# A change to a kernel

A Trainium2 kernel in Tile for eight cores. Each change is traced through the code before it is run; then its result is given, and at the end why.

## The inputs

From the reference program:

~~~python
kernel_name = 'mk_prb_d2_jaxref_r8_179cee'
~~~

The reference program's inputs, by name, type and shape, before any split over the cores:

~~~text
L0_attn_x: bfloat16 [4, 1024, 128]
L0_attn_w_kv_down: bfloat16 [128, 128]
L0_attn_w_kv_up: bfloat16 [128, 2048]
L0_attn_w_q: bfloat16 [128, 1024]
L0_attn_w_out: bfloat16 [1024, 128]
L0_ffn_w_gate: bfloat16 [352, 128]
L0_ffn_w_up: bfloat16 [352, 128]
L0_ffn_w_down: bfloat16 [128, 352]
L1_attn_wq: bfloat16 [128, 128]
L1_attn_bq: bfloat16 [128]
L1_attn_wk: bfloat16 [128, 128]
L1_attn_bk: bfloat16 [128]
L1_attn_wv: bfloat16 [128, 128]
L1_attn_bv: bfloat16 [128]
L1_attn_wo: bfloat16 [128, 128]
L1_attn_bo: bfloat16 [128]
L1_attn_rel_bias: bfloat16 [32, 16]
L1_ffn_W1: bfloat16 [512, 128]
L1_ffn_b1: bfloat16 [512]
L1_ffn_W2: bfloat16 [128, 512]
L1_ffn_b2: bfloat16 [128]
~~~

## The kernel

This version passes the check below. Parts that the changes do not touch are left out, as marked.

~~~python
import numpy as np
from concourse import bass, mybir
from concourse.libnrt import (
    PhysicalAddress,
    get_dma_mask_from_physical,
    logical_to_physical_core_id,
    TRN2_NUM_CORES_PER_NODE as NODE,
)
AF = mybir.ActivationFunctionType
ALU = mybir.AluOpType
AX = mybir.AxisListType
F32, F16, BF, U32, I32 = (mybir.dt.float32, mybir.dt.float16, mybir.dt.bfloat16, mybir.dt.uint32, mybir.dt.int32)
GROUPS = [list(range(8))]
NEG = -1.0e30
S8 = float(np.sqrt(8.0))
EXPMASK = 0x7F800000
SHIFT = 25.0
RC_HI, RC_LO = 1e27, 1e-35
def input_shard_spec():
    b = ("core_a", "core_b")
    return {
        "L0_attn_x": (b, None, None),
        "L0_attn_w_q": (None, "hbm"),
        "L0_attn_w_out": ("hbm", None),
        "L0_ffn_w_gate": ("hbm", None),
        "L0_ffn_w_up": ("hbm", None),
        "L0_ffn_w_down": (None, "hbm"),
    }
def _phys(arm, rank):
    base = arm.logical - arm.logical % 8
    return logical_to_physical_core_id((base + rank) % NODE, arm.node_id_4, trn_type="TRN2")
def _route(arm, dst_rank):
    pd = _phys(arm, dst_rank)
    return dict(
        dma_engine_mask=get_dma_mask_from_physical(arm.pa.phys % NODE, pd),
        pid=PhysicalAddress.from_phys(pd).pnc,
        routing_id=arm.pa.rid,
    )
def _n_engines(arm, src, dst):
    return bin(get_dma_mask_from_physical(_phys(arm, src), _phys(arm, dst))).count("1")
def _buckets():
    r = np.arange(-127, 257)
    n = r
    nf = np.maximum(n, 1).astype(np.float32)
    large = 16 + (np.log(nf / np.float32(16)) / np.float32(np.log(8.0)) * np.float32(16)).astype(np.int32)
    large = np.minimum(large, 31)
    return np.maximum(np.where(n < 16, n, large), 0)
def kernel(tc, ins, outs):
    nc = tc.nc
    out = outs[0]
    mm = nc.tensor.matmul
    V, A, G = nc.vector, nc.scalar, nc.gpsimd
    import ml_dtypes
    eye = np.eye(128)
    kk, qq = np.meshgrid(np.arange(128), np.arange(128), indexing="ij")
    mT = np.where(kk > qq, NEG, 0.0)
    c_f32 = nc.inline_tensor(eye.astype(np.float32), name="c_eye32")
    c_f16 = nc.inline_tensor(eye.astype(np.float16), name="c_eye16")
    fl = eye[::-1]
    c_flip = nc.inline_tensor(np.concatenate([fl, np.roll(fl, 64, 0)], 1).astype(np.float16), name="c_flip")
    c_bf = nc.inline_tensor(np.concatenate([eye, mT, mT.T, np.roll(eye, 64, 0), np.roll(mT, 64, 0)], 1).astype(ml_dtypes.bfloat16), name="c_bf")
    sel = np.zeros((128, 8, 128))
    for p in range(2):
        for h in range(8):
            sel[64 * p + h, h, :] = 1.0
    c_sel = nc.inline_tensor(sel.astype(np.float16), name="c_sel")
    bk = _buckets()
    oh = (np.arange(32)[:, None] == bk[None, :]).astype(np.float32)
    oh[31, :] -= 1.0
    c_oh = nc.inline_tensor(oh.astype(ml_dtypes.bfloat16), name="c_oh")
    qL = np.zeros((5, 4, 4, 32))
    kL = np.zeros((5, 4, 4, 32))
    kL[0, :, :, 8] = 1.0
    for r in range(4):
        qL[1 + r, :, :, 9 + r] = S8
    qR = np.zeros((2, 5, 512))
    kR = np.zeros((5, 1024))
    qR[:, 0] = 1.0
    kR[0] = 1.0
    for r in range(3):
        qR[:, 1 + r, : 128 * (r + 1)] = 1.0
        kR[1 + r, 128 * (r + 1) : 128 * (r + 2)] = 1.0
    qR[0, 4] = 1.0
    kR[4, 512:] = 1.0
    c_qL = nc.inline_tensor(qL.reshape(5, 512).astype(np.float16), name="c_qL")
    c_kL = nc.inline_tensor(kL.reshape(5, 512).astype(np.float16), name="c_kL")
    c_qR = nc.inline_tensor(qR.reshape(10, 512).astype(np.float16), name="c_qR")
    c_kR = nc.inline_tensor(kR.astype(np.float16), name="c_kR")
    vm = np.zeros((128, 2), np.float32)
    for v in range(2):
        vm[(np.arange(128) // 32) % 2 == v, v] = 1.0 / S8
    c_vm = nc.inline_tensor(vm, name="c_vm")
    hf = np.zeros((2, 128, 1), np.float32)
    hf[1] = 1.0
    c_hf = nc.inline_tensor(hf.reshape(256, 1), name="c_hf")
    from contextlib import ExitStack
    with ExitStack() as es:
        cp = es.enter_context(tc.sbuf_pool(name="cp", bufs=1))
        wk2 = es.enter_context(tc.sbuf_pool(name="wk2", bufs=2))
        dr = es.enter_context(tc.tile_pool(name="dr", bufs=1, space=bass.MemoryType.DRAM))
        def T(shape, dt, name, tag=None):
            return cp.tile(shape, dt, name=name, tag=tag or name)
        wt = T([128, 512], BF, "wt")
        G.memset(wt[:], 0.0)
        epst = T([128, 1], F32, "epst")
        G.memset(epst[:], 1e-5)
        mhalf = T([128, 4], F32, "mhalf")
        G.memset(mhalf[:], -0.5)
        xb = T([128, 8, 128], BF, "xb")
        xsrc = ins["L0_attn_x"][:, :, :].rearrange("b (t p) c -> p (b t) c", p=128)
        nc.sync.dma_start(out=xb[:, 0, :], in_=xsrc[:, 0, :])
        id16 = T([128, 128], F16, "id16")
        nc.scalar.dma_start(out=id16[:], in_=c_f16[:, :])
        nc.sync.dma_start(out=xb[:, 1:4, :], in_=xsrc[:, 1:4, :])
        wkvd = T([128, 128], BF, "wkvd")
        nc.scalar.dma_start(out=wkvd[:], in_=ins["L0_attn_w_kv_down"][:, :])
        wq0 = T([128, 512], BF, "wq0")
        nc.scalar.dma_start(out=wq0[:], in_=ins["L0_attn_w_q"][:, :])
        pid_s = nc.sync.partition_id()
        h_s = pid_s % 2
        wkv = T([128, 2, 512], BF, "wkv")
        wsrc = ins["L0_attn_w_kv_up"]
        nc.sync.dma_start(out=wkv[:, 0, :], in_=wsrc[:, bass.ds(h_s * 512, 512)])
        cbf = T([128, 5, 128], BF, "cbf")
        nc.sync.dma_start(out=cbf[:], in_=c_bf[:, :].rearrange("p (a b) -> p a b", a=5))
        idbf, mskT, mskN = cbf[:, 0, :], cbf[:, 1, :], cbf[:, 2, :]
        nc.sync.dma_start(out=xb[:, 4:8, :], in_=xsrc[:, 4:8, :])
        pid_g = nc.gpsimd.partition_id()
        h_g = pid_g % 2
        id32 = T([128, 128], F32, "id32")
        nc.sync.dma_start(out=id32[:], in_=c_f32[:, :])
        nc.sync.dma_start(out=wkv[:, 1, :], in_=wsrc[:, bass.ds(h_s * 512 + 1024, 512)])
        csel = T([128, 8, 128], F16, "csel")
        nc.sync.dma_start(out=csel[:], in_=c_sel[:, :, :])
        wgu = T([88, 4, 128], BF, "wgu")
        nc.sync.dma_start(out=wgu[:, 0:2, :], in_=ins["L0_ffn_w_gate"][:, :].rearrange("(a p) c -> p a c", p=88))
        nc.sync.dma_start(out=wgu[:, 2:4, :], in_=ins["L0_ffn_w_up"][:, :].rearrange("(a p) c -> p a c", p=88))
        wdn = T([128, 176], BF, "wdn")
        nc.sync.dma_start(out=wdn[:], in_=ins["L0_ffn_w_down"][:, :])
        wo0 = T([128, 4, 128], BF, "wo0")
        nc.sync.dma_start(out=wo0[:], in_=ins["L0_attn_w_out"][:, :].rearrange("(c p) n -> p c n", p=128))
        wl1raw = {}
        for nm in ("wq", "wk", "wv", "wo"):
            wl1raw[nm] = T([128, 128], BF, "l1" + nm)
            nc.sync.dma_start(out=wl1raw[nm][:], in_=ins["L1_attn_" + nm][:, :])
        rb = T([32, 16], BF, "rb")
        nc.sync.dma_start(out=rb[:], in_=ins["L1_attn_rel_bias"][:, :])
        coh = T([32, 384], BF, "coh")
        nc.sync.dma_start(out=coh[:], in_=c_oh[:, :])
        flip = T([128, 2, 128], F16, "flip")
        nc.sync.dma_start(out=flip[:].rearrange("p a b -> p (a b)"), in_=c_flip[:, :])
        hfl = T([128, 1], F32, "hfl")
# ... lines 153 to 188 left out
        def l1_zeros():
            for t in (twq, twk, qLt, kLt, qRt, kRt, *mpad):
                G.memset(t[:], 0.0)
            nc.sync.dma_start(out=qLt[0:5].rearrange("r a b c -> r (a b c)"), in_=c_qL[:, :])
            nc.sync.dma_start(out=kLt[0:5].rearrange("r a b c -> r (a b c)"), in_=c_kL[:, :])
            nc.sync.dma_start(out=qRt[0:5], in_=c_qR[bass.ds(h_s * 5, 5), :])
            nc.sync.dma_start(out=kRt[0:5], in_=c_kR[:, :])
        def l1_ones():
            G.memset(v1[:], 0.0)
            G.memset(v1[:, :, :, 8:9], 1.0)
        def ln_mv(src, n, nm):
            st = T([128, n, 6], F32, nm + "st")
            mv = T([128, n, 2], F32, nm + "mv")
            for t in range(n):
                V.bn_stats(out=st[:, t, :], in_=src(t))
                V.bn_aggr(out=mv[:, t, :], in_=st[:, t, :])
            return mv
        def ln_eps(mv, n, nm):
            v = T([128, n], F32, nm + "v")
            V.tensor_scalar(out=v[:], in0=mv[:, :, 1], scalar1=1e-5, scalar2=None, op0=ALU.add)
            return v
        def ln_rs(mv, n, nm):
            r = T([128, n], F32, nm + "r")
            G.tensor_tensor(out=r[:], in0=ln_eps(mv, n, nm)[:], in1=mhalf[:, 0:n], op=ALU.pow)
            return r
        def quant(x3, P, nb, out3, nm):
            bc = lambda ap: ap.unsqueeze(2).to_broadcast([P, nb, 16])
            sc = T([P, nb], F32, nm + "sc")
            y = wk2.tile([P, nb, 16], F32, tag="qy", name=nm + "y")
            def scale():
                am = T([P, nb], F32, nm + "am")
                V.tensor_reduce(out=am[:], in_=x3, axis=AX.X, op=ALU.max, apply_absolute_value=True)
                V.tensor_scalar(out=sc[:], in0=am[:], scalar1=float(np.float32(1.0 / 6.0)), scalar2=1e-12, op0=ALU.mult, op1=ALU.max)
                rc = T([P, nb], F32, nm + "rc")
                V.tensor_scalar(out=rc[:], in0=sc[:], scalar1=1.0 + 2.0**-22, scalar2=None, op0=ALU.mult)
                V.reciprocal(rc[:], rc[:])
                G.tensor_tensor(out=y[:], in0=x3, in1=bc(rc[:]), op=ALU.mult)
            def round_():
                K = wk2.tile([P, nb, 16], F32, tag="qK", name=nm + "K")
                V.tensor_scalar(out=K[:].bitcast(U32), in0=y[:].bitcast(U32), scalar1=EXPMASK, scalar2=None, op0=ALU.bitwise_and)
                V.tensor_scalar(out=K[:], in0=K[:], scalar1=1.0, scalar2=1.5 * 2.0**22, op0=ALU.max, op1=ALU.mult)
                V.tensor_tensor(out=y[:], in0=y[:], in1=K[:], op=ALU.add)
                V.tensor_tensor(out=y[:], in0=y[:], in1=K[:], op=ALU.subtract)
                G.tensor_tensor(out=out3, in0=y[:], in1=bc(sc[:]), op=ALU.mult)
            return scale, round_
        blk = lambda i: slice(128 * i, 128 * i + 128)
        def warm(o):
            n = o.shape[-1]
            mm(o, wt[:, 0:128], wt[:, 0:n], start=True, stop=True)
        with tc.collective(replica_groups=GROUPS, shared_outs=[rx[:], gat[:]], sems=6) as cc:
# ... lines 239 to 242 left out
            def big(name):
                return ps0.tile([128, 1024], F32, tag="st", bufs=3, name=name)
            def small(name, dt=F32, tag="m"):
                return ps0.tile([128, 512 if dt == F32 else 1024], dt, tag=tag, bufs=1, name=name)
# ... lines 247 to 249 left out
            latT = T([128, 1024], F16, "latT")
            qT = T([128, 4, 1024], F16, "qT", "qT")
            kT = T([128, 4, 1024], F16, "kT", "kT")
            oT = T([128, 8, 512], F16, "oT")
            tx = T([128, 8, 128], F16, "tx")
# ... lines 255 to 258 left out
            def norm0(ts, mv, r):
                for i, t in enumerate(ts):
                    last = V.tensor_scalar(out=xn16[:, t, :], in0=xb[:, t, :], scalar1=mv[:, i, 0:1], scalar2=r[:, i : i + 1], op0=ALU.subtract, op1=ALU.mult)
                return last
            def norm32(ts, mv, r):
                for i, t in enumerate(ts):
                    G.tensor_scalar(out=xn[:, t, :], in0=xb[:, t, :], scalar1=mv[:, i, 0:1], scalar2=r[:, i : i + 1], op0=ALU.subtract, op1=ALU.mult)
            def copy(eng, out, in_):
                (V.tensor_copy if eng is V else A.copy)(out=out, in_=in_)
            def front_t(t0, n):
                pt = small("pxT", F16)
                for i in range(n):
                    nc.tensor.transpose(pt[:, blk(i)], xn16[:, t0 + i, :], id16[:])
                A.copy(out=xnT[:, toks(t0, n)], in_=pt[:, 0 : 128 * n])
            def front_l(t0, n, eng, pre=0):
                p = small("plat", tag="m" if n == 4 else "po")
                for _ in range(pre):
                    warm(p[:, 0:512])
                mm(p[:, 0 : 128 * n], wkvd[:], xnT[:, toks(t0, n)], start=True, stop=True)
                copy(eng, latT[:, toks(t0, n)], p[:, 0 : 128 * n])
            def front_qk(dst, wsb, src, t0, n, c0, eng, scale=None):
                w = 128 if n == 1 else 512
                m = 512 // w if n == 1 else 2
                p = big("pqk")
                for d in range(m):
                    mm(p[:, w * d : w * d + 128 * n], wsb[:, blk(c0 + d)], src[:, toks(t0, n)], start=True, stop=True)
                o, i = dst[:, c0 : c0 + m, toks(t0, n)], p[:, 0 : w * m].rearrange("p (c n) -> p c n", c=m)[:, :, 0 : 128 * n]
                if scale:
                    A.mul(o, i, scale)
                else:
                    copy(eng, o, i)
            front_q = lambda t0, n, c0: front_qk(qT, wq0, xnT, t0, n, c0, A, 0.125)
            front_k = lambda t0, n, c0, eng: front_qk(kT, wkv[:, 0], latT, t0, n, c0, eng)
            def front_v(t, eng):
                p = big("pv")
                for d in range(2):
                    mm(p[:, half(d)], latT[:, blk(t + d)], wkv[:, 1, :], start=True, stop=True)
                copy(eng, v0[:, t : t + 2, :, 0:64], p[:].rearrange("p (t h d) -> p t h d", t=2, h=8))
            def rows(par):
                return slice(64 * par, 64 * par + 64)
            def normalise(j, po, par, hs):
                V.reciprocal(rcs[:, j, 4 * par : 4 * par + 4], po[:, :, 64])
                V.tensor_tensor(out=o16s[j][:].rearrange("p a b d -> p (a b) d")[:, hs, :], in0=po[:, :, 0:64], in1=rcs[:, j, 4 * par : 4 * par + 4].unsqueeze(2).to_broadcast([128, 4, 64]), op=ALU.mult)
            o16s = {}
            def true_banks(j, par):
                hs = [2 * c + par for c in range(4)]
                off = [(h, i) for h in hs for i in range(j)]
                return [[(h, j) for h in hs]] + [off[4 * b : 4 * b + 4] for b in range(len(off) // 4)]
            def true_max(j):
                mp = wk2.tile([128, 8, 8], F32, tag="mp", name="mp")
                for b in range(j + 1):
                    for par in range(2):
                        bl = true_banks(j, par)[b]
                        tl = big("s")
                        if b == 0:
                            mm(tl[:, 0:512], idbf, mskN.unsqueeze(1).to_broadcast([128, 4, 128]), start=True, stop=False)
                        for n, (h, i) in enumerate(bl):
                            mm(tl[:, blk(n)], qT[rows(par), h // 2, blk(j)], kT[rows(par), h // 2, blk(i)], start=(b > 0 and n == 0), stop=(n == 3))
                        t3 = tl[:, 0:512].rearrange("p (n k) -> p n k", n=4)
                        if b == 0:
                            V.tensor_reduce(out=mp[:, par::2, j], in_=t3, axis=AX.X, op=ALU.max)
                        else:
                            for n, (h, i) in enumerate(bl):
                                V.tensor_reduce(out=mp[:, h, i : i + 1], in_=tl[:, blk(n)], axis=AX.X, op=ALU.max)
                mg = mneg[j % 2]
                V.tensor_reduce(out=mg[:, 0:8], in_=mp[:, :, 0 : j + 1], axis=AX.X, op=ALU.max, negate=True)
                V.tensor_copy(mg[:, 64:72], mg[:, 0:8])
                return mg
            def true_scores(j, mt, par):
                pus = {}
                for b in range(j + 1):
                    bl = true_banks(j, par)[b]
                    tl = big("st")
                    if b == 0:
                        mm(tl[:, 0:512], idbf, mskT.unsqueeze(1).to_broadcast([128, 4, 128]), start=True, stop=False)
                    for n, (h, i) in enumerate(bl):
                        mm(tl[:, blk(n)], kT[rows(par), h // 2, blk(i)], qT[rows(par), h // 2, blk(j)], start=(b > 0 and n == 0), stop=False)
                    for n, (h, i) in enumerate(bl):
                        mm(tl[:, blk(n)], csel[rows(par), h, :], mt[rows(par), :], start=False, stop=(n == 3))
                    pu = wk2.tile([128, 512], BF, tag="put", name="put")
                    A.activation(pu[:], tl[:, 0:512], AF.Exp)
                    for n in range(4):
                        pus[bl[n]] = pu[:, blk(n)]
                return pus
            def true_values(j, par, pus, tag):
                if par == 0:
                    o16s[j] = wk2.tile([128, 2, 4, 64], F16, tag="o16", name="o16")
                po = small("po", tag=tag)
                po3 = po[:, 0:260].rearrange("p (h d) -> p h d", h=4)
                for c in range(4):
                    h = 2 * c + par
                    for i in range(j + 1):
                        mm(po3[:, c, :], pus[(h, i)], v0[:, i, h, :], start=(i == 0), stop=(i == j))
                normalise(j, po3, par, slice(par, 8, 2))
            def transpose_o(j, cs=range(4), tag="m"):
                p = small("poT", F16, tag=tag)
                for c in cs:
                    nc.tensor.transpose(p[:, blk(c)], o16s[j][:, c // 2, 2 * (c % 2) : 2 * (c % 2) + 2, :].rearrange("p a b -> p (a b)") , id16[:])
                sl = slice(128 * cs[0], 128 * cs[-1] + 128)
                V.tensor_copy(oT[:, j, sl], p[:, sl])
            mbig = T([128, 15, 128], BF, "mbig")
            def mask_table():
                G.memset(mbig[:, 0:7, :], 0.0)
                G.tensor_copy(mbig[:, 7, :], mskN)
                G.memset(mbig[:, 8:15, :], NEG)
            def true_pair(j, c):
                qf = wk2.tile([128, 128], F16, tag="qf", bufs=1, name="qf")
                V.tensor_copy(qf[:], qT[:, bass.ds(c, 1), bass.ds(128 * j, 128)].rearrange("p a b -> p (a b)"))
                kf = pp0.tile([128, 1024], F16, tag="pu", name="kf")
                V.tensor_copy(kf[:], kT[:, bass.ds(c, 1), :].rearrange("p a b -> p (a b)"))
                po = small("pof", tag="po")
                po3 = po[:, 0:130].rearrange("p (h d) -> p h d", h=2)
                for par in range(2):
                    tl = big("stf")
                    for b in range(2):
                        mm(tl[:, half(b)], idbf, mbig[:, bass.ds(7 - j + 4 * b, 4), :].rearrange("p a b -> p (a b)"), start=True, stop=False)
                        mm(tl[:, half(b)], qf[rows(par), :], kf[rows(par), half(b)], start=False, stop=True)
                    nm = wk2.tile([128, 1], F32, tag="nmf", name="nmf")
                    V.tensor_reduce(out=nm[:], in_=tl[:], axis=AX.X, op=ALU.max, negate=True)
                    pu = pp0.tile([128, 1024], BF, tag="pu", name="puf")
                    A.activation(pu[:], tl[:], AF.Exp, bias=nm[:, 0:1])
                    pt = small("ptf", BF)
                    for i in range(8):
                        nc.tensor.transpose(pt[:, blk(i)], pu[:, blk(i)], idbf)
                    puT = pp0.tile([128, 1024], BF, tag="pu", name="putf")
                    V.tensor_copy(puT[:], pt[:])
                    for i in range(8):
                        mm(po3[:, par, :], puT[:, blk(i)], v0[:, i, bass.ds(2 * c + par, 1), :].rearrange("p a b -> p (a b)"), start=(i == 0), stop=(i == 7))
                rcf = wk2.tile([128, 2], F32, tag="rcf", name="rcf")
                V.reciprocal(rcf[:], po3[:, :, 64])
                of = wk2.tile([128, 2, 64], F16, tag="of", name="of")
                V.tensor_tensor(out=of[:], in0=po3[:, :, 0:64], in1=rcf[:].unsqueeze(2).to_broadcast([128, 2, 64]), op=ALU.mult)
                p = small("poTf", F16)
                nc.tensor.transpose(p[:, 0:128], of[:].rearrange("p a b -> p (a b)"), id16[:])
                V.tensor_copy(oT[:, bass.ds(j, 1), bass.ds(128 * c, 128)].rearrange("p a b -> p (a b)"), p[:, 0:128])
            def true_finish(j):
                pf = small("pff")
                for c in range(4):
                    mm(pf[:, 0:128], oT[:, bass.ds(j, 1), blk(c)].rearrange("p a b -> p (a b)"), wo0[:, c, :], start=(c == 0), stop=False)
                for a in range(2):
                    mm(pf[:, 0:128], hqT[:, a, bass.ds(128 * j, 128)], wdT[:, a, :], start=False, stop=(a == 1))
                V.tensor_copy(tx[:, bass.ds(j, 1), :].rearrange("p a b -> p (a b)"), pf[:, 0:128])
            pend = []
            pos = {}
            def unit(j, c):
                w = 128 * (j + 1)
                if j < 4:
                    t = big("st")
                    tl = [t[:, 512 * par : 512 * par + 512] for par in range(2)]
                else:
                    tl = [big("st")[:] for _ in range(2)]
                if j < 5:
                    warm(tl[0][:, 0:512])
                for i in range(j + 1):
                    for par in range(2):
                        mm(tl[par][:, blk(i)], kT[rows(par), c, blk(i)], qT[rows(par), c, blk(j)], start=(i % 4 == 0), stop=(i % 4 == 3 and i < j))
                for x in range(2):
                    for par in range(2):
                        mm(tl[par][:, blk(j)], cbf[rows(par), 3 * x, :], cbf[rows(par), 3 * x + 1, :], start=False, stop=(x == 1))
                pu = pp0.tile([128, 2, w], BF, tag="pu", name="pu")
                for par in range(2):
                    h = 2 * c + par
                    A.activation(pu[:, par, :], tl[par][:, 0:w], AF.Exp, bias=nb[:, h : h + 1])
                pend.append((j, c, pu))
            def drain(n=0):
                while len(pend) > n:
                    j, c, pu = pend.pop(0)
                    if c == 0:
                        o16s[j] = wk2.tile([128, 2, 4, 64], F16, tag="o16", name="o16")
                    if c % 2 == 0:
                        pos[j] = small("po", tag="po")
                    po3 = pos[j][:, 0:260].rearrange("p (h d) -> p h d", h=4)
                    for par in range(2):
                        h = 2 * c + par
                        for i in range(j + 1):
                            mm(po3[:, 2 * (c % 2) + par, :], pu[:, par, blk(i)], v0[:, i, h, :], start=(i == 0), stop=(i == j))
                    if c % 2:
                        a = c // 2
                        normalise(j, po3, a, slice(4 * a, 4 * a + 4))
                    if c == 3:
                        late.append(j)
            late = []
            def attend(*todo):
                for j, c, *work in todo:
                    unit(j, c)
                    drain(1)
                    for w in work:
                        w()
                    if late and late[0] < j and c:
                        transpose_o(late.pop(0))
            def residual(sl):
                n = sl.stop - sl.start
                o = bass.ds(h_g * 4 + sl.start, n) if sl.start < 4 else bass.ds(sl.start - h_g * 4, n)
                G.tensor_tensor(out=xs[:, o, :], in0=xb[:, sl, :], in1=tx[:, sl, :], op=ALU.add)
            def finish_mm(pf, j, cs, ffn, first, last):
                todo = [(hqT[:, a, blk(j)], wdT[:, a, :]) for a in range(2) if ffn] + [(oT[:, j, blk(c)], wo0[:, c, :]) for c in cs]
                for n, (l, r) in enumerate(todo):
                    mm(pf, l, r, start=(first and n == 0), stop=(last and n == len(todo) - 1))
            def finish_out(pf, js):
                sl = slice(js[0], js[-1] + 1)
                V.tensor_copy(tx[:, sl, :], pf[:, 0 : 128 * len(js)].rearrange("p (a b) -> p a b", b=128))
                if js[-1] < 7:
                    residual(sl)
            def finish0(*js):
                pf = small("pf")
                for n, j in enumerate(js):
                    finish_mm(pf[:, blk(n)], j, range(4), True, True, True)
                finish_out(pf, js)
            wguq = T([88, 4, 128], F32, "wguq")
            wguT = T([128, 352], F32, "wguT")
            wdq = T([128, 176], F16, "wdq")
            wdT = T([88, 2, 128], F16, "wdT")
            q_wgu = quant(wgu[:].rearrange("p a (n s) -> p (a n) s", s=16), 88, 32, wguq[:].rearrange("p a (n s) -> p (a n) s", s=16), "qwg")
            q_wdn = quant(wdn[:].rearrange("p (n s) -> p n s", s=16), 128, 11, wdq[:].rearrange("p (n s) -> p n s", s=16), "qwd")
            def ffn_wgt():
                p = small("pwg")
                for a in range(4):
                    nc.tensor.transpose(p[:, 88 * a : 88 * a + 88], wguq[:, a, :], id32[0:88, 0:88])
                V.tensor_copy(wguT[:], p[:, 0:352])
            def ffn_wdt():
                p = small("pwd", F16)
                for a in range(2):
                    nc.tensor.transpose(p[0:88, blk(a)], wdq[:, 88 * a : 88 * a + 88], id16[:])
                V.tensor_copy(wdT[:], p[0:88, 0:256].rearrange("p (a b) -> p a b", a=2))
            hqT = T([88, 2, 1024], F16, "hqT")
            fx = {}
            def ffn_x(n):
                xq = fx["xq", n] = wk2.tile([128, 4, 128], F32, tag="xq", bufs=1, name="xq")
                fx["qx", n] = quant(xn[:, 4 * n : 4 * n + 4, :].rearrange("p a (n s) -> p (a n) s", s=16), 128, 32, xq[:].rearrange("p a (n s) -> p (a n) s", s=16), f"qx{n}")
                fx["qx", n][0]()
            def ffn_xt(n):
                xqT = fx["xqT", n] = wk2.tile([128, 512], F32, tag="xqT", bufs=1, name="xqT")
                p = small("pxq")
                for t in range(4):
                    nc.tensor.transpose(p[:, blk(t)], fx["xq", n][:, t, :], id32[:])
                V.tensor_copy(xqT[:], p[:])
                fx["hid", n] = wk2.tile([128, 4, 176], F32, tag="hid", bufs=1, name="hid")
            def ffn_gu(n, t):
                xqT, hid = fx["xqT", n], fx["hid", n]
                p = big("pgu")
                p3 = p[:].rearrange("p (t n) -> p t n", t=2)
                for d in range(2):
                    mm(p3[:, d, 0:352], xqT[:, blk(t + d)], wguT[:], start=True, stop=True)
                th = wk2.tile([128, 2, 176], F32, tag="th", name="th")
                A.activation(th[:], p3[:, :, 0:176], AF.Tanh, scale=0.5)
                sg = wk2.tile([128, 2, 176], F32, tag="sg", name="sg")
                V.scalar_tensor_tensor(out=sg[:], in0=th[:], scalar=1.0, in1=p3[:, :, 0:176], op0=ALU.add, op1=ALU.mult)
                V.scalar_tensor_tensor(out=hid[:, t : t + 2, :], in0=sg[:], scalar=0.5, in1=p3[:, :, 176:352], op0=ALU.mult, op1=ALU.mult)
            def ffn_h(n):
                hq = fx["hq", n] = wk2.tile([128, 4, 176], F16, tag="hq", bufs=1, name="hq")
                fx["qh", n] = quant(fx["hid", n][:].rearrange("p a (n s) -> p (a n) s", s=16), 128, 44, hq[:].rearrange("p a (n s) -> p (a n) s", s=16), f"qh{n}")
                fx["qh", n][0]()
            def ffn_ht(n):
                p = small("phq", F16)
                for a in range(2):
                    for t in range(4):
                        nc.tensor.transpose(p[0:88, blk(4 * a + t)], fx["hq", n][:, t, 88 * a : 88 * a + 88], id16[:])
                V.tensor_copy(hqT[:, :, 512 * n : 512 * n + 512], p[0:88, :].rearrange("p (a n) -> p a n", a=2))
            wl1 = {}
            def l1_weights():
                p = small("pwl", BF)
                for n, nm in enumerate(("wq", "wk", "wv", "wo")):
                    nc.tensor.transpose(p[:, blk(n)], wl1raw[nm][:], idbf)
                p4 = lambda n: p[:, blk(n)].rearrange("p (g i d) -> p g i d", g=4, i=4)
                V.tensor_copy(twq[:, :, :, 0:8], p4(0))
                V.tensor_copy(twk[:, :, :, 0:8], p4(1))
                tvo = T([128, 2, 128], BF, "tvo")
                V.tensor_copy(tvo[:].rearrange("p a b -> p (a b)"), p[:, 256:512])
                wl1["wv"], wl1["wo"] = tvo[:, 0, :], tvo[:, 1, :]
            tab = T([128, 2, 16, 2, 128], F16, "tab")
            tabx = T([128, 2, 16, 128], F16, "tabx")
            def l1_tables():
                p = small("pvec")
                mm(p[0:16, 0:384], rb[:], coh[:], start=True, stop=True)
                vec = T([16, 384], F16, "vec")
                V.tensor_copy(vec[:], p[0:16, 0:384])
                vd = dr.tile([16, 384], F16, name="vd")
# ... lines 536 to 549 left out
            def l1_subdiag():
                for a in range(2):
                    V.tensor_scalar(out=tabx[:, a], in0=tab[:, a, :, 1, :], scalar1=hfl[:, 0:1], scalar2=None, op0=ALU.mult)
            def ternary(w, nm):
                a = T([128, 4, 128], BF, nm + "a")
                s1 = T([128, 1], F32, nm + "s1")
                def asum():
                    V.tensor_reduce(out=s1[:], in_=w[:].rearrange("p a b -> p (a b)"), axis=AX.X, op=ALU.add, apply_absolute_value=True)
                def codes():
                    p = small("pt" + nm)
                    mm(p[:, 0:1], ones32[:], s1[:], start=True, stop=True)
                    th = T([128, 2], F32, nm + "th")
                    V.tensor_scalar(out=th[:, 0:1], in0=p[:, 0:1], scalar1=1.0 / 65536.0, scalar2=1e-8, op0=ALU.mult, op1=ALU.max)
                    V.tensor_scalar(out=th[:, 0:1], in0=th[:, 0:1], scalar1=0.5, scalar2=None, op0=ALU.mult)
                    V.tensor_scalar(out=th[:, 1:2], in0=th[:, 0:1], scalar1=-1.0, scalar2=None, op0=ALU.mult)
                    V.tensor_scalar(out=a[:], in0=w[:], scalar1=th[:, 0:1], scalar2=None, op0=ALU.is_gt)
                    V.scalar_tensor_tensor(out=a[:], in0=w[:], scalar=th[:, 1:2], in1=a[:], op0=ALU.is_lt, op1=ALU.subtract)
                def turn():
                    p = alloc[0]("pu" + nm, BF)
                    for c in range(4):
                        nc.tensor.transpose(p[:, blk(c)], a[:, c, :], idbf)
                    wts[nm] = T([128, 4, 128], BF, nm + "t")
                    V.tensor_scalar(out=wts[nm][:].rearrange("p a b -> p (a b)"), in0=p[:, 0:512], scalar1=-1.0, scalar2=None, op0=ALU.mult)
                return asum, codes, turn
            alloc = [small]
            tern1, tern2 = ternary(wt1, "w1"), ternary(wt2, "w2")
            wts = {}
            b1f = T([128, 4], F32, "b1f")
            G.tensor_copy(b1f[:], b1[:])
            def l1_consts():
                p = alloc[0]("pcr")
                mm(p[0:1, 0:128], bvc[:], wl1["wo"], start=True, stop=True)
                crow = wts["crow"] = T([1, 128], F32, "crow")
                V.tensor_tensor(out=crow[:], in0=p[0:1, 0:128], in1=bob2[:, 0, :], op=ALU.add)
                V.tensor_tensor(out=crow[:], in0=crow[:], in1=bob2[:, 1, :], op=ALU.add)
            nb = T([128, 8], F32, "nb")
            run = lambda f, *a: (lambda: f(*a))
            def first_tile():
                pus = [true_scores(0, mt0, par) for par in range(2)]
                true_values(0, 0, pus[0], "po")
                true_values(0, 1, pus[1], "m")
                late.append(0)
            with tc.manual_schedule(engines={mybir.EngineType.PE, mybir.EngineType.Activation, mybir.EngineType.DVE, mybir.EngineType.Pool}):
                w = big("warm")
                expt = T([128, 1], F32, "expt")
                A.activation(expt[:], epst[:], AF.Exp)
# ... lines 596 to 599 left out
                norm0([0], mvA, rA)
                front_t(0, 1)
                front_l(0, 1, A)
                mvB = ln_mv(lambda t: xb[:, 1 + t, :], 3, "lnB")
# ... lines 604 to 607 left out
                mg0 = true_max(0)
                front_t(1, 3)
                front_l(1, 3, A, 2)
                front_q(1, 3, 0)
                front_k(1, 3, 0, A)
                p = small("pm", F16)
                nc.tensor.transpose(p[:, 0:128], mg0[:], id16[:])
                cmin = T([8, 1], F32, "cmin")
                V.tensor_reduce(out=cmin[:], in_=p[0:8, 0:128], axis=AX.X, op=ALU.min)
                dg = T([8, 8], F32, "dg")
                V.tensor_scalar(out=dg[:], in0=id32[0:8, 0:8], scalar1=cmin[:, 0:1], scalar2=None, op0=ALU.mult)
                mt0 = wk2.tile([128, 128], F16, tag="mt", name="mt")
                V.tensor_copy(mt0[:], p[:, 0:128])
                p = small("pcb")
                mm(p[:, 0:8], ones32[0:8, :], dg[:], start=True, stop=True)
                V.tensor_scalar(out=nb[:], in0=p[:, 0:8], scalar1=SHIFT, scalar2=None, op0=ALU.add)
                mvC = ln_mv(lambda t: xb[:, 4 + t, :], 4, "lnC")
                rC = ln_rs(mvC, 4, "lnC")
                front_v(0, V)
                last = norm0([4, 5, 6, 7], mvC, rC)
                norm32([0], mvA, rA)
                norm32([1, 2, 3], mvB, rB)
                norm32([4, 5, 6, 7], mvC, rC)
            with tc.issue_after(last.ins), tc.manual_schedule(engines={mybir.EngineType.PE, mybir.EngineType.Activation, mybir.EngineType.Pool}):
                attend(
                    (1, 0, run(front_q, 1, 3, 2)),
                    (1, 1, run(front_k, 1, 3, 2, V)),
                    (1, 2, first_tile, run(front_v, 2, A)),
                    (1, 3, run(front_t, 4, 4), q_wgu[0]),
                    (2, 0, run(front_l, 4, 4, A), q_wgu[1]),
                    (2, 1, run(front_q, 4, 4, 0), run(front_k, 4, 4, 0, V)),
                    (2, 2, run(front_q, 4, 4, 2), q_wdn[0], l1_zeros),
                    (2, 3, run(front_k, 4, 4, 2, V)),
                    (3, 0, run(front_v, 4, A), ffn_wgt),
                    (3, 1, run(ffn_x, 0)),
                    (3, 2, run(front_v, 6, V), q_wdn[1]),
                    (3, 3, l1_tables, lambda: fx["qx", 0][1]()),
                    (4, 0, l1_weights, run(ffn_x, 1)),
                    (4, 1, mask_table),
                    (4, 2, run(ffn_xt, 0), lambda: fx["qx", 1][1]()),
                    (4, 3, run(ffn_gu, 0, 0)),
                    (5, 0, run(ffn_gu, 0, 2), tern1[0]),
                    (5, 1, run(ffn_h, 0), l1_ones),
                    (5, 2, run(ffn_xt, 1), l1_subdiag),
                    (5, 3, run(ffn_gu, 1, 0), ffn_wdt),
                    (6, 0, run(ffn_gu, 1, 2), tern1[1]),
                    (6, 1, lambda: fx["qh", 0][1]()),
                    (6, 2, run(ffn_h, 1), tern1[2]),
                    (6, 3, run(ffn_ht, 0), tern2[0]),
                    (7, 0, run(finish0, 0, 1, 2, 3), lambda: fx["qh", 1][1]()),
                    (7, 1),
                    (7, 2, tern2[1]),
                    (7, 3, run(ffn_ht, 1), run(transpose_o, 7, (0, 1))),
                )
                drain()
                ext = T([128, 2], F32, "ext")
                V.tensor_reduce(out=ext[:, 0:1], in_=rcs[:].rearrange("p a b -> p (a b)"), axis=AX.X, op=ALU.max)
                V.tensor_reduce(out=ext[:, 1:2], in_=rcs[:].rearrange("p a b -> p (a b)"), axis=AX.X, op=ALU.min)
                pf = small("pf")
                for n, j in enumerate((4, 5, 6)):
                    finish_mm(pf[:, blk(n)], j, range(4), True, True, True)
                pf7 = big("pf7")
                finish_mm(pf7[:, 0:128], 7, (0, 1), True, True, False)
                transpose_o(7, (2, 3), "po")
                bad = T([128, 1], F32, "bad")
                V.tensor_scalar(out=bad[:], in0=ext[:, 0:1], scalar1=RC_HI, scalar2=None, op0=ALU.is_gt)
                V.scalar_tensor_tensor(out=bad[:], in0=ext[:, 1:2], scalar=RC_LO, in1=bad[:], op0=ALU.is_lt, op1=ALU.add)
                finish_out(pf, (4, 5, 6))
                p = big("pbad")
                mm(p[0:1, 0:1], bad[:], ones32[:, 0:1], start=True, stop=True)
                nbad = T([1, 1], I32, "nbad")
                V.tensor_copy(nbad[:], p[0:1, 0:1])
                finish_mm(pf7[:, 0:128], 7, (2, 3), False, False, True)
                finish_out(pf7, (7,))
            w1t = wts["w1"]
            rv = nc.values_load(nbad[0:1, 0:1], min_val=0, max_val=256)
            with tc.If(rv > 0):
                with tc.For_i(1, 8, 1) as j:
                    with tc.For_i(0, 4, 1) as c:
                        true_pair(j, c)
                    true_finish(j)
                residual(slice(0, 4))
                residual(slice(4, 7))
            for arm in tc.SwitchCoreId([mybir.EngineType.Pool], n=4 * NODE):
                d = 4 * ((arm.logical % 8) ^ 1) % 8
                for n in range(2):
                    o = d if n == 0 else 4 - d
                    cc.remote_dma(rx[:, 4 * n : 4 * n + 4, :], tx[:, o : o + 4, :], remote_sem=cc.sems[5 * n], **_route(arm, (arm.logical % 8) ^ 1))
# ... lines 696 to 701 left out
            def big1(name="d", dt=F32):
                return ps1.tile([128, 1024 if dt == F32 else 2048], dt, tag="d", bufs=3, name=name)
            def misc(name, dt=F32):
                return ps1.tile([128, 512 if dt == F32 else 1024], dt, tag="m", bufs=1, name=name)
            x1 = T([128, 8, 128], F32, "x1", "x32")
            xm16 = T([128, 8, 128], F16, "xm16", "x16")
            xmT = T([128, 1024], F16, "xmT", "xT")
            q1 = T([128, 2, 4, 512], F16, "q1", "qT")
            k1 = T([128, 4, 1024], F16, "k1", "kT")
            g1 = T([128, 4, 512], BF, "g1")
            qaug = {}
            def ln1(n):
# ... lines 714 to 717 left out
                else:
# ... lines 719 to 722 left out
                    A.activation(expt1[:], sd[:, 0:1], AF.Gelu)
                for i, t in enumerate(ts):
                    last = V.tensor_scalar(out=xm16[:, t, :], in0=x1[:, t, :], scalar1=mv[:, i, 0:1], scalar2=r[:, i : i + 1], op0=ALU.subtract, op1=ALU.mult)
                return last
            def turn1(n):
                pt = misc("pxmT", F16)
                for i in range(4):
                    nc.tensor.transpose(pt[:, blk(i)], xm16[:, 4 * n + i, :], id16[:])
                for i in range(2):
                    A.copy(out=xmT[:, 512 * n + 256 * i : 512 * n + 256 * i + 256], in_=pt[:, 256 * i : 256 * i + 256])
            def const_q(g, p):
                mm(p[:, 0:512], qLt[:, g].rearrange("p a b -> p (a b)"), qRt[:], start=True, stop=False)
            def const_k(g, n, p):
                s = slice(512 * n, 512 * n + 512)
                mm(p[:, 0:512], kLt[:, g].rearrange("p a b -> p (a b)"), kRt[:, s], start=True, stop=False)
            def proj_q(g, where=None, ready=False):
                p = where or misc("pq1")
                if not ready:
                    const_q(g, p)
                mm(p[:, 0:512], twq[:, g].rearrange("p a b -> p (a b)"), xmT[:, 0:512], start=False, stop=True)
                split = [lambda v=v: A.activation(q1[:, v, g, :], p[:, 0:512], AF.Copy, scale=vmask[:, v : v + 1]) for v in range(2)]
                split[0]()
                if ready:
                    return split[1]
                split[1]()
            def proj_k(g, n, where=None, ready=False):
                p = where or misc("pk1")
                s = slice(512 * n, 512 * n + 512)
                if not ready:
                    const_k(g, n, p)
                mm(p[:, 0:512], twk[:, g].rearrange("p a b -> p (a b)"), xmT[:, s], start=False, stop=True)
                A.copy(out=k1[:, g, s], in_=p[:, 0:512])
            def ffn1(c):
                p = big1("ph1")
                for d in range(2):
                    mm(p[:, 512 * d : 512 * d + 512], w1t[:, c + d, :], xmT[:, 0:512], start=True, stop=True)
                for d in range(2):
                    A.activation(g1[:, c + d, :], p[:, 512 * d : 512 * d + 512], AF.Gelu, bias=b1f[:, c + d : c + d + 1])
            def values1():
                p = big1("pv1")
                for t in range(8):
                    mm(p[:, blk(t)], xmT[:, blk(t)], wl1["wv"], start=(t % 4 == 0), stop=(t % 4 == 3))
                A.copy(out=v1[:, :, :, 0:8], in_=p[:].rearrange("p (t h d) -> p t h d", t=8, h=16))
            def rw(i):
                return slice(32 * i, 32 * i + 32)
            def rw2(u):
                return slice(64 * u, 64 * u + 64)
            def sub(t, r, x, h):
                return tab[r, x, h, 1, :] if t else tabx[r, x, h, :]
# ... lines 772 to 775 left out
            def maxes(d, pre=0):
# ... lines 777 to 779 left out
                if (v, n, tt) == (0, 0, 0):
                    mps[s_] = wk2.tile([128, 2, 4, 2], F32, tag="mp1", name="mp1")
                tl = big1()
                bd = {t: "d", (t - 1) % 8: "s"}
                hit = [k for k in bd if k // 4 == n]
                def scores():
                    for _ in range(pre):
                        warm(tl[:, 0:512])
                    for u in range(2):
                        mm(tl[:, 512 * u : 512 * u + 512], q1[rw2(u), v, g, blk(t)], k1[rw2(u), g, 512 * n : 512 * n + 512], start=True, stop=(not hit))
                def band():
                    for m, k in enumerate(hit):
                        for x in range(2):
                            for u in range(2):
                                h = 4 * g + 2 * u + v
                                r = rw2(u)
                                tb = tab[r, x, h, 0, :] if bd[k] == "d" else sub(t, r, x, h)
                                c = 64 * (x == u)
                                o = 512 * u + 128 * (k % 4) + c
                                mm(tl[:, o : o + 64], tb, flip[r, x, c : c + 64], start=False, stop=(x == 1 and m == len(hit) - 1))
                    V.tensor_reduce(out=mps[s_][:, tt, v::2, n], in_=tl[:].rearrange("p (u k) -> p u k", u=2), axis=AX.X, op=ALU.max)
                return scores, band
            def augment_max(s_, v):
                V.tensor_reduce(out=mpad[s_ % 2][:, v, :, v::2, 8], in_=mps[s_][:, :, v::2, :], axis=AX.X, op=ALU.max, negate=True)
            def augment(s_, v):
                tp, g = steps[s_]
                p = misc("pma")
                mm(p[:, 0:256], id16[:], q1[:, v, g, 256 * tp : 256 * tp + 256], start=True, stop=False)
                for tt in range(2):
                    mm(p[:, blk(tt)], mpad[s_ % 2][:, v, tt].rearrange("p a b -> p (a b)"), id16[:], start=False, stop=(tt == 1))
                qa = qaug[s_, v] = wk2.tile([128, 256], F16, tag="qa", bufs=4, name="qa")
                A.copy(out=qa[:], in_=p[:, 0:256])
            def exps(a):
# ... lines 813 to 815 left out
                qa = qaug[s_, v]
                tl = big1()
                todo = []
                for e in range(2):
# ... lines 820 to 826 left out
                def scores():
                    for e in range(2):
                        k = 2 * kk + e
                        for u in range(2):
                            mm(tl[:, 512 * u + 256 * e : 512 * u + 256 * e + 256], k1[rw2(u), g, blk(k)], qa[rw2(u), :], start=(e == 0), stop=(e == 1 and not todo))
                def band():
                    for n, (a0, a1, f) in enumerate(todo):
                        for x in range(2):
                            for u in range(2):
                                r = rw2(u)
                                mm(tl[:, 512 * u + a0 : 512 * u + a1], flip[r, x, :], f(r, x, 4 * g + 2 * u + v), start=False, stop=(x == 1 and n == len(todo) - 1))
                    pu = pp1.tile([128, 1024], BF, tag="pu1", name="pu1")
                    A.activation(pu[:], tl[:], AF.Exp)
                    for u in range(2):
                        for e in range(2):
                            pts[s_, 2 * u + v, 2 * kk + e] = pu[:, 512 * u + 256 * e : 512 * u + 256 * e + 256]
                return scores, band
            def values(s_, kk, heads=range(4)):
                g = steps[s_][1]
                if s_ % 2 == 0 and kk == 0 and s_ // 2 not in po1:
                    po1[s_ // 2] = ps1.tile([128, 512], F32, tag="o", bufs=1, name="po1")
                o = po1[s_ // 2][:, 256 * (s_ % 2) : 256 * (s_ % 2) + 256]
                for e in range(2):
                    k = 2 * kk + e
                    for i in heads:
                        mm(o[rw(i), :], v1[:, k, 4 * g + i, :], pts.pop((s_, i, k)), start=(k == 0), stop=(k == 7), tile_position=(0, 32 * i))
            oTs = {}
            def out_a(s_):
                o = po1[s_ // 2][:, 256 * (s_ % 2) : 256 * (s_ % 2) + 256]
                oTs[s_] = wk2.tile([128, 256], BF, tag="oTs", name="oTs")
                A.copy(out=oTs[s_][:], in_=o)
            def out_b(s_):
                tp, g = steps[s_]
                if g == 0:
                    o16s1[tp] = wk2.tile([128, 2, 16, 8], F16, tag="o161", name="o161")
# ... lines 862 to 866 left out
                rc = wk2.tile([128, 2, 4], F32, tag="rc1", name="rc1")
# ... lines 868 to 871 left out
            def fin1(tp, deep=False):
                o16 = o16s1.pop(tp)
                pf = big1("pf1") if deep else None
                if deep:
                    fin_ffn(tp, pf)
                p = misc("poT2", F16)
                for tt in range(2):
                    nc.tensor.transpose(p[:, blk(tt)], o16[:, tt].rearrange("p a b -> p (a b)"), id16[:])
                oT1 = wk2.tile([128, 256], F16, tag="oT1", name="oT1")
                A.copy(out=oT1[:], in_=p[:, 0:256])
                yield
                if not deep:
                    pf = misc("pf1")
                    fin_ffn(tp, pf)
                for tt in range(2):
                    mm(pf[:, blk(tt)], oT1[:, blk(tt)], wl1["wo"], start=False, stop=(tt == 1))
                yield
                ys[tp] = T([128, 256], BF, f"y{tp}")
                V.tensor_tensor(out=ys[tp][:], in0=pf[:, 0:256], in1=x1[:, 2 * tp : 2 * tp + 2, :].rearrange("p a b -> p (a b)"), op=ALU.add)
                yield
            def fin_ffn(tp, pf):
                for tt in range(2):
                    for c in range(4):
                        mm(pf[:, blk(tt)], g1[:, c, blk(2 * tp + tt)], wts["w2"][:, c, :], start=(tt + c == 0), stop=False)
                    mm(pf[:, blk(tt)], ones32[0:1, :], wts["crow"][:], start=False, stop=False)
            def send(tp, y):
                for arm in tc.SwitchCoreId([mybir.EngineType.Pool], n=4 * NODE):
                    rank = arm.logical % 8
                    cc.remote_dma(gat[:, rank, 2 * tp : 2 * tp + 2, :], y[:].rearrange("p (a b) -> p a b", a=2), remote_sem=cc.sems[1 + tp], **_route(arm, 0))
                    if rank == 0:
                        cc.wait_inc(cc.sems[1 + tp], sum(_n_engines(arm, r, 0) for r in range(8)), acquire=[gat[:]])
                for tt in range(2):
                    (nc.sync, nc.scalar if tp else nc.sync)[tt].dma_start(
                        out=out[:, :, :].rearrange("b (h t p) c -> p (b h) t c", h=2, p=128)[:, :, 2 * tp + tt, :],
                        in_=gat[:, :, 2 * tp + tt, :],
                    )
            LEAD = 7
# ... lines 909 to 929 left out
                    def after_max(d):
                        if d % 4 == 3:
                            augment_max(d // 8, (d // 4) % 2)
                    def both_k(g):
                        p = big1("pk1")
                        for n in range(2):
                            proj_k(g, n, p[:, half(n)])
# ... lines 937 to 997 left out
~~~

## The check

Each version is built for the chip and then run in the instruction-level simulator with its race detector on. The run must end, and the outputs must be finite and agree with the reference within bounds. A version can fail by a data race, a semaphore race, a deadlock, NaN or inf, wrong values, a read of memory that it has not written, or a refusal by the build. The simulator fills memory that was never written with NaN and refuses most reads of bytes that still belong to an earlier tile. Tile gives a tile its slot at its first write; tiles of one tag take their slots in the order in which the code first writes them, while other ready work may be reordered; a deadlock over slots is found when the kernel is built.

## Change 1, to the kernel above

~~~diff
--- before.py
+++ after.py
@@ -58,7 +58,7 @@
     c_f16 = nc.inline_tensor(eye.astype(np.float16), name="c_eye16")
     fl = eye[::-1]
     c_flip = nc.inline_tensor(np.concatenate([fl, np.roll(fl, 64, 0)], 1).astype(np.float16), name="c_flip")
-    c_bf = nc.inline_tensor(np.concatenate([eye, mT, mT.T, np.roll(eye, 64, 0), np.roll(mT, 64, 0)], 1).astype(ml_dtypes.bfloat16), name="c_bf")
+    c_bf = nc.inline_tensor(np.concatenate([eye, mT, mT.T], 1).astype(ml_dtypes.bfloat16), name="c_bf")
     sel = np.zeros((128, 8, 128))
     for p in range(2):
         for h in range(8):
@@ -121,8 +121,8 @@
         wkv = T([128, 2, 512], BF, "wkv")
         wsrc = ins["L0_attn_w_kv_up"]
         nc.sync.dma_start(out=wkv[:, 0, :], in_=wsrc[:, bass.ds(h_s * 512, 512)])
-        cbf = T([128, 5, 128], BF, "cbf")
-        nc.sync.dma_start(out=cbf[:], in_=c_bf[:, :].rearrange("p (a b) -> p a b", a=5))
+        cbf = T([128, 3, 128], BF, "cbf")
+        nc.sync.dma_start(out=cbf[:], in_=c_bf[:, :].rearrange("p (a b) -> p a b", a=3))
         idbf, mskT, mskN = cbf[:, 0, :], cbf[:, 1, :], cbf[:, 2, :]
         nc.sync.dma_start(out=xb[:, 4:8, :], in_=xsrc[:, 4:8, :])
         pid_g = nc.gpsimd.partition_id()
@@ -411,14 +411,13 @@
                     warm(tl[0][:, 0:512])
                 for i in range(j + 1):
                     for par in range(2):
-                        mm(tl[par][:, blk(i)], kT[rows(par), c, blk(i)], qT[rows(par), c, blk(j)], start=(i % 4 == 0), stop=(i % 4 == 3 and i < j))
-                for x in range(2):
-                    for par in range(2):
-                        mm(tl[par][:, blk(j)], cbf[rows(par), 3 * x, :], cbf[rows(par), 3 * x + 1, :], start=False, stop=(x == 1))
+                        mm(tl[par][:, blk(i)], kT[rows(par), c, blk(i)], qT[rows(par), c, blk(j)], start=(i % 4 == 0), stop=(i % 4 == 3 or i == j))
                 pu = pp0.tile([128, 2, w], BF, tag="pu", name="pu")
                 for par in range(2):
                     h = 2 * c + par
                     A.activation(pu[:, par, :], tl[par][:, 0:w], AF.Exp, bias=nb[:, h : h + 1])
+                d = pu[:, :, blk(j)]
+                G.affine_select(out=d, in_=d, pattern=[[0, 2], [1, 128]], base=0, channel_multiplier=-1, compare_op=ALU.is_ge, fill=0.0)
                 pend.append((j, c, pu))
             def drain(n=0):
                 while len(pend) > n:
@@ -441,10 +440,10 @@
             def attend(*todo):
                 for j, c, *work in todo:
                     unit(j, c)
-                    drain(1)
+                    drain(2)
                     for w in work:
                         w()
-                    if late and late[0] < j and c:
+                    if late and late[0] < j and c > 1:
                         transpose_o(late.pop(0))
             def residual(sl):
                 n = sl.stop - sl.start
@@ -632,8 +631,8 @@
                 attend(
                     (1, 0, run(front_q, 1, 3, 2)),
                     (1, 1, run(front_k, 1, 3, 2, V)),
-                    (1, 2, first_tile, run(front_v, 2, A)),
-                    (1, 3, run(front_t, 4, 4), q_wgu[0]),
+                    (1, 2, run(front_v, 2, A)),
+                    (1, 3, first_tile, run(front_t, 4, 4), q_wgu[0]),
                     (2, 0, run(front_l, 4, 4, A), q_wgu[1]),
                     (2, 1, run(front_q, 4, 4, 0), run(front_k, 4, 4, 0, V)),
                     (2, 2, run(front_q, 4, 4, 2), q_wdn[0], l1_zeros),
@@ -657,15 +656,16 @@
                     (7, 0, run(finish0, 0, 1, 2, 3), lambda: fx["qh", 1][1]()),
                     (7, 1),
                     (7, 2, tern2[1]),
-                    (7, 3, run(ffn_ht, 1), run(transpose_o, 7, (0, 1))),
+                    (7, 3, run(ffn_ht, 1)),
                 )
+                pf = big("pf")
+                for n, j in enumerate((4, 5, 6)):
+                    finish_mm(pf[:, blk(n)], j, range(4), True, True, True)
+                transpose_o(7, (0, 1))
                 drain()
                 ext = T([128, 2], F32, "ext")
                 V.tensor_reduce(out=ext[:, 0:1], in_=rcs[:].rearrange("p a b -> p (a b)"), axis=AX.X, op=ALU.max)
                 V.tensor_reduce(out=ext[:, 1:2], in_=rcs[:].rearrange("p a b -> p (a b)"), axis=AX.X, op=ALU.min)
-                pf = small("pf")
-                for n, j in enumerate((4, 5, 6)):
-                    finish_mm(pf[:, blk(n)], j, range(4), True, True, True)
                 pf7 = big("pf7")
                 finish_mm(pf7[:, 0:128], 7, (0, 1), True, True, False)
                 transpose_o(7, (2, 3), "po")
~~~

### Trace

1. Hunks in diff order.
 a. `c_bf` falls from five 128-column blocks to three: eye, mT, mT.T.
 b. `cbf` becomes `[128, 3, 128]` and its DMA uses `a=3`.
 c. `unit`: the mask matmuls that used blocks 0, 1, 3, 4 go; `stop` gains `i == j`; a Pool `affine_select` is added on `pu[:, :, blk(j)]`.
 d. `attend`: `drain(1)` becomes `drain(2)`; the transpose condition becomes `c > 1`.
 e. `first_tile` moves from (1,2) to (1,3).
 f. `transpose_o(7,(0,1))` leaves the (7,3) work list. `pf` for tiles 4, 5, 6 moves ahead of the last `drain()` and goes from tag `m` to tag `st`.

2. Constant. `np.concatenate([eye, mT, mT.T], 1)` is `[128, 384]`; `a=3` gives `[128, 3, 128]`, equal to the tile. Are blocks 3 or 4 still read? The printed readers are `idbf, mskT, mskN` (blocks 0, 1, 2), and the only user of `3 * x + 1` is deleted. Nothing printed reads past block 2. SBUF use shrinks.

3. PSUM groups in `unit`. j=1: `t` is one two-bank tile, `tl[0]` the first bank and `tl[1]` the second. i=0 has start, i=1 has start False and stop True. `warm(tl[0][:, 0:512])` left bits set over bank 0, but the i=0 matmul clears the whole bank's bits, as the Trainium skill's PSUM page says, so block 1 overwrites. j=3: stop at i=3. j=5: two tiles; start at i=0 and i=4, stop at i=3 and i=5. j=7: stops at 3 and 7. Every bank opens with a start, and the two row halves write different banks. Closed.

4. Mask sense. `mm(tl, kT[...], qT[...])` computes lhsT.T @ rhs, so the partition is the key and the column the query. The select's affine value is `0 - partition + 0*par + col` = q - k; `is_ge` keeps k <= q and fills 0.0 elsewhere. The removed constant masked `kk > qq`, the same set. The pattern counts 2 and 128 match `pu[:, :, blk(j)]`, which is `[128, 2, 128]`. j=0 does not pass through `unit`; `first_tile` keeps its own mask through `mskT`.

5. Operand legality and order of the select. `pu` is BF16 in SBUF, so the GpSimd rule against PSUM is not met. It reads and writes the same partitions in place, so each Q7 core touches only its own lanes. Readers are the `drain` matmuls on `pu[:, par, blk(i)]`; at i=j they read bytes the select wrote. Both are traced accesses to one tile, so Tile emits the wait from ACT to Pool and from Pool to PE; `manual_schedule` fixes queue order and does not remove those.

6. Can exp of the now unmasked upper triangle overflow? The bias is `nb`, the negated per-head maximum over tile 0's rows plus 25. A future key would need a score about 63 above that maximum to overflow fp32. The other, unmasked blocks already draw keys under the same bias, and normalised inputs give no reason for such a gap. The select replaces rather than multiplies, so no NaN arises from it.

7. Queue with lag 2. After (1,0) pend holds 1; after (1,1), 2; (1,2) pops (1,0); (1,3) pops (1,1); (2,0) pops (1,2); (2,1) pops (1,3). Tag `po` has one buffer, and `pos[1]` is open between popping (1,0) and (1,1). Would `first_tile`, which takes `po`, land inside that span? At (1,2) it would; the new place (1,3) runs its work after `drain(2)` popped (1,1) and `normalise` read the tile. The tile is free then, so there is no cycle. `front_l(4,4)` has n=4 and takes `m`. Middle trip j=4: (4,2) pops (4,0), (4,3) pops (4,1); no work item there uses `po`.

8. `o16`, two buffers. `o16s[1]` is first written at (1,3), then `o16s[0]` in `first_tile`. That appends 0 to `late`, and the check after the work list at (1,3) has 0 < 1 and c=3, so tile 0 is transposed there. `o16s[2]` is first written on popping (2,1), at (2,3); `o16s[1]` was completed at (2,1) and transposed at (2,2). In general tile j is transposed at (j+1,2), before `o16s[j+2]` is written. Tiles 0 to 3 are in `oT` by (4,2), ahead of `finish0` at (7,0).

9. `pu` slots. The buffer count of `pp0` is in omitted lines. Three `pu` can be wanted at once. If only two existed, exp of unit u+2 would wait for the value matmuls of unit u. On PE those follow the scores of u+2, which need only `st` slots freed by work earlier in the text, and the select of u precedes that of u+2 on Pool. No cycle closes even then. `true_pair` also keeps `kf` while using `puf` and `putf`.

10. Pool order. Each select waits for an exp whose PE and ACT predecessors come earlier in the text; the neighbouring `quant` multiplies wait for DVE results of earlier or the same work. For instance `ffn_wgt` at (3,0) needs `wguq`, written by Pool at (2,0). Every dependency points back in program order, so the extra Pool instructions delay but do not block.

11. Tail. After (7,3) pend is (7,2), (7,3); (7,0) and (7,1) were popped, so half 0 of `o16s[7]` is written. `transpose_o(7,(0,1))` reads `c // 2` = 0 only. `pf` reads `oT` 4 to 6: tile 6 is popped at (7,1) and transposed at (7,2). It reads `hqT` columns 512 to 895, written by `ffn_ht(1)` in the (7,3) list, before `pf`; `wdT` came at (5,3).

12. `st` slots at the tail: `pf`, `pf7`, `pbad` are three tiles in three slots. (7,3)'s tiles are released by exps that precede. `pf` stays live through `finish_out(pf, (4,5,6))`, and the last `drain()` takes only `po`. Its three groups share one bank, but each finishes before the next start, and clearing bits leaves the data. `pf7` has its own two banks, so its open group is not cleared by `pbad` or the transposes on `m` and `po`. `rcs` is complete after `drain()`, before `ext` reads it.

13. Weighing: no printed line yields a fault. The riskiest new access is the in-place Pool select between ACT's exp and PE's value matmuls; the traced read of `pu[:, par, blk(i)]` in `drain` closes it. The riskiest ordering is `po` with one buffer, closed by moving `first_tile` to (1,3). What is left is the unseen detail of the builder's `affine_select` handling. The forecast is a pass.

Verdict before the run: it passes the check (chance of passing: 86 in 100).

### Result

The version passed the check.

## Why change 1 passed

A near version deadlocked:

~~~text
concourse.bass_interp.DeadlockException: Deadlock detected!
Tile po_437 (needed by I-438, InstMatmult from kernel.py::351) is waiting for a slot of tag 'po' (without tag= or offset=, a tile's tag is its name) of pool 'ps0' (bufs=1); all of that tag's slots are held by po_407.
If the tiles on a line above must be live at the same time, raise bufs= for their tag or give some of them another tag.
Core 0, ins I-439, InstMatmult from kernel.py::351 deadlocked waiting for instruction I-438, InstMatmult from kernel.py::351 to start in instruction I-439
[cut]
~~~

From that version to this one:

~~~diff
--- before.py
+++ after.py
@@ -444,5 +444,5 @@
                     for w in work:
                         w()
-                    if late and late[0] < j and c:
+                    if late and late[0] < j and c > 1:
                         transpose_o(late.pop(0))
             def residual(sl):
@@ -632,6 +632,6 @@
                     (1, 0, run(front_q, 1, 3, 2)),
                     (1, 1, run(front_k, 1, 3, 2, V)),
-                    (1, 2, first_tile, run(front_v, 2, A)),
-                    (1, 3, run(front_t, 4, 4), q_wgu[0]),
+                    (1, 2, run(front_v, 2, A)),
+                    (1, 3, first_tile, run(front_t, 4, 4), q_wgu[0]),
                     (2, 0, run(front_l, 4, 4, A), q_wgu[1]),
                     (2, 1, run(front_q, 4, 4, 0), run(front_k, 4, 4, 0, V)),
@@ -657,13 +657,14 @@
                     (7, 1),
                     (7, 2, tern2[1]),
-                    (7, 3, run(ffn_ht, 1), run(transpose_o, 7, (0, 1))),
+                    (7, 3, run(ffn_ht, 1)),
                 )
+                pf = big("pf")
+                for n, j in enumerate((4, 5, 6)):
+                    finish_mm(pf[:, blk(n)], j, range(4), True, True, True)
+                transpose_o(7, (0, 1))
                 drain()
                 ext = T([128, 2], F32, "ext")
                 V.tensor_reduce(out=ext[:, 0:1], in_=rcs[:].rearrange("p a b -> p (a b)"), axis=AX.X, op=ALU.max)
                 V.tensor_reduce(out=ext[:, 1:2], in_=rcs[:].rearrange("p a b -> p (a b)"), axis=AX.X, op=ALU.min)
-                pf = small("pf")
-                for n, j in enumerate((4, 5, 6)):
-                    finish_mm(pf[:, blk(n)], j, range(4), True, True, True)
                 pf7 = big("pf7")
                 finish_mm(pf7[:, 0:128], 7, (0, 1), True, True, False)
~~~

The change could most easily have broken at the one buffer of tag `po` in `ps0`. With `drain(2)`, the pop of (1,0) comes at (1,2). It takes `po` as `pos[1]`. `normalise`, the last reader, runs only when (1,1) is popped, at (1,3). Between those two points nothing else on the in-order PE queue may ask for `po`.

The near version kept `first_tile` in the (1,2) work list. Its `true_values(0, 0, pus[0], "po")` therefore asked for the slot while `pos[1]` held it. The value matmuls of (1,1), which must precede the release, stood behind it on the PE queue.

The message shows po_437 waiting with all slots held by po_407. The `kernel.py::351` it names, counted back from the first diff's hunk header, is the `mm` in `true_values`. po_407 is then `pos[1]`, by the pop order.

The passing line is `(1, 3, first_tile, run(front_t, 4, 4), q_wgu[0])`: its work runs after `drain(2)` has popped (1,1) and issued `normalise`. The deciding rule, from the message and the code, is that a tile waits until its tag has a free slot, and this tag has one. The in-place Pool select is ordered by Tile's tracked accesses to `pu`.

On a chip. No chip run of this version is shown, and a pass in the simulator leaves that open.

The trace in hindsight. The forecast was right. Step 7 decided it: recounted, (1,2) pops (1,0) and (1,3) pops (1,1), so `po` is occupied exactly where the near version put `first_tile`, which the step said would collide. Steps 8, 11 and 12 recount correctly: `o16s[2]` is first written at (2,3), after tile 1 is transposed at (2,2), and `pf` reads `hqT` columns 512 to 895.

Step 9 could not see the buffer count of `pp0` and argued that two would do; the pass shows only that the real count suffices. Step 6 rested on a guess about score size; the pass shows only that no harm came of it on the tested inputs. The doubt about how the builder takes `affine_select` is settled for the build and the simulator.

To carry over. When a software-pipeline lag is raised and `manual_schedule` fixes the PE order, recount for each single-buffer PSUM tag the span from first write to last reader, and check that no work item interleaved in that span takes the same tag on the in-order PE queue.
